# A change to a kernel

A Trainium2 kernel in raw Bass. Each change is traced through the code before it is run; then its result is given, and at the end why.

## The inputs

The reference program's inputs, by name, type and shape:

~~~text
x: float32 [2, 1024, 256]
ctx_1024: float32 [2, 64, 256]
mask_BxS2_if1: int32 [2, 64]
mask_BxS2_ik1: int32 [2, 64]
L0_attn_Wq: float32 [256, 256]
L0_attn_Wk: float32 [256, 64]
L0_attn_Wv: float32 [256, 64]
L0_attn_Wo: float32 [256, 256]
L0_xattn_Wq: float32 [256, 256]
L0_xattn_bq: float32 [256]
L0_xattn_Wk: float32 [256, 256]
L0_xattn_bk: float32 [256]
L0_xattn_Wv: float32 [256, 256]
L0_xattn_bv: float32 [256]
L0_xattn_Wo: float32 [256, 256]
L0_xattn_bo: float32 [256]
L0_ffn_gate_w: float32 [256, 8]
L0_ffn_bias: float32 [8]
L0_ffn_up_w: float32 [8, 256, 1024]
L0_ffn_up_b: float32 [8, 1024]
L0_ffn_down_w: float32 [8, 1024, 256]
L0_ffn_down_b: float32 [8, 256]
L0_ffn_sw_up: float32 [256, 1024]
L0_ffn_sb_up: float32 [1024]
L0_ffn_sw_down: float32 [1024, 256]
L0_ffn_sb_down: float32 [256]
L1_attn_time_mix_k: float32 [256]
L1_attn_time_mix_v: float32 [256]
L1_attn_time_mix_r: float32 [256]
L1_attn_time_decay: float32 [256]
L1_attn_time_first: float32 [256]
L1_attn_Wk: float32 [256, 256]
L1_attn_Wv: float32 [256, 256]
L1_attn_Wr: float32 [256, 256]
L1_attn_Wo: float32 [256, 256]
L1_attn_ln_w: float32 [256]
L1_attn_ln_b: float32 [256]
L1_xattn_Wq_w: float32 [256, 256]
L1_xattn_Wq_b: float32 [256]
L1_xattn_Wk_w: float32 [256, 256]
L1_xattn_Wk_b: float32 [256]
L1_ffn_w_gate: float32 [16, 256]
L1_ffn_w1_e: float32 [16, 128, 256]
L1_ffn_w3_e: float32 [16, 128, 256]
L1_ffn_w2_e: float32 [16, 256, 128]
L1_ffn_w1_s: float32 [256, 256]
L1_ffn_w3_s: float32 [256, 256]
L1_ffn_w2_s: float32 [256, 256]
~~~

## The kernel

This version passes the check below. Parts that the changes do not touch are left out, as marked.

~~~python
import math
from contextlib import ExitStack
import numpy as np
import concourse.bass as bass
from concourse import mybir
F32 = mybir.dt.float32
BF16 = mybir.dt.bfloat16
I32 = mybir.dt.int32
ALU = mybir.AluOpType
ACT = mybir.ActivationFunctionType
AX_X = mybir.AxisListType.X
ds = bass.ds
P = 128
B, S, D = 2, 1024, 256
T = B * S
NT = T // P
TB = S // P
KD = D // P
# ... lines 19 to 27 left out
class Scope:
    def __init__(self, nc, name):
        self.nc, self.name, self.stack, self.sems = nc, name, ExitStack(), []
    def sb(self, name, shape, dt=F32):
        return self.stack.enter_context(self.nc.sbuf_tensor(f"{self.name}_{name}", shape, dt))
    def ps(self, name, shape, dt=F32):
        return self.stack.enter_context(self.nc.psum_tensor(f"{self.name}_{name}", shape, dt))
    def sem(self, name):
        s = self.stack.enter_context(self.nc.semaphore(f"{self.name}_{name}"))
        self.sems.append(s.num)
        return s
    def close(self, spent=None):
        self.stack.close()
        if spent is not None:
            spent += self.sems
def zero_semaphores(nc, spent):
# ... lines 44 to 49 left out
    with nc.Block() as block:
        @block.gpsimd
        def _(pool):
            for lo, hi in runs:
                pool.sem_clear(range(lo, hi))
# ... lines 55 to 57 left out
class Chain:
    def __init__(self, eng, sem, passed=None):
        self.eng, self.sem, self.n, self.base, self.passed = eng, sem, 0, 0, passed
# ... lines 61 to 64 left out
    def wait(self, n=None):
# ... lines 66 to 72 left out
        self.before, self.per = self.n, per
# ... lines 74 to 87 left out
def iteration_plan():
    plan = []
# ... lines 90 to 117 left out
PLAN = iteration_plan()
# ... lines 119 to 128 left out
TRANSPOSES = ("trm", "trK", "trQ", "otr")
RING, SPARE = 3, 2
class Placed:
    def __init__(self, plan, base, uses=TRANSPOSES + ("mx",)):
        self.plan, self.base, self.at, self.count = plan, base, [], [0] * len(base)
        turn = 0
        for step in plan:
            bank = None
            if step[0] in uses:
                bank = turn % len(base)
                turn += 1
                self.count[bank] += 1
            self.at.append((bank, self.count[bank] if bank is not None else None))
    def steps(self):
        for (what, k), (bank, n) in zip(self.plan, self.at):
            yield what, k, bank, (self.base[bank] + n if bank is not None else None)
    def value(self, step):
        bank, n = self.at[self.plan.index(step)]
        return bank, self.base[bank] + n
    def after(self, times=1):
        return [b + times * c for b, c in zip(self.base, self.count)]
def looped(plan, i, banks, uses, before=None):
# ... lines 151 to 153 left out
class Prologue(Placed):
    def __init__(self, plan):
        self.plan, self.base, self.at, self.count = plan, [0] * (RING + SPARE), [], [0] * (RING + SPARE)
        turns = {"mx": 0, "tr": 0}
        for n, (what, k) in enumerate(plan):
            kind = "mx" if what == "mx" or n < 2 else "tr"
            bank = turns[kind] % RING if kind == "mx" else RING + turns[kind] % SPARE
            turns[kind] += 1
            self.count[bank] += 1
            self.at.append((bank, self.count[bank]))
PRO = Prologue(PROLOGUE)
MID = Placed(PLAN, PRO.after()[:RING])
SIX = Placed(PLAN_6, MID.after(6))
# ... lines 167 to 173 stand in the diff
    q_sb = y_sb
    k_sb = sb("k", [P, B * KVH, TB, HD])
# ... lines 176 to 180 left out
    lent = G.W.up[:, 0:5, :, :].rearrange("p e k f -> p (e k f)")
# ... lines 182 to 188 left out
    x_in, w_in, c_in = [sem(f"x_in{n}") for n in range(3)], sem("w_in"), sem("c_in")
# ... lines 190 to 197 left out
    rest_k = [sb(f"rest_k{p}", [P, TB, HD]) for p in range(2)]
    rest_m = sb("rest_m", [P, TB, REP])
# ... lines 200 to 206 stand in the diff
    RBb = [RB[:, n, :].bitcast(BF16) for n in range(RING + SPARE)]
    ST = RB[:, RING:RING + 4, :]
    OT = ps("OT", [P, 512])
# ... lines 210 to 221 left out
    def build(eng, ch, i, p, ready, copies=True):
# ... lines 223 to 248 left out
    with nc.Block() as block:
        @block.sync
        def _(sp):
            def load_x(n):
                part = slice(XCUT[n], XCUT[n + 1])
                sp.dma_start(xTb[:, :, part], a["xT"][:, :, part]).then_inc(x_in[n], 16)
            sp.dma_start(wqkv[:, :, :], a["Wqkv"]).then_inc(w_in, 16)
            load_x(0)
            sp.dma_start(cos[:, :, :], a["cos"]).then_inc(c_in, 16)
            sp.dma_start(sin[:, :, :], a["sin"]).then_inc(c_in, 16)
            load_x(1)
            load_x(2)
            sp.dma_start(G.x_sb[:, :, :], a["x"]).then_inc(G.x_loaded, 16)
            X.load(sp, a)
            G.prefetch_rows(sp)
            G.prefetch_up(sp, (5, 8))
            sp.wait_ge(v_read, RINGP + NT)
            G.prefetch_up(sp, (0, 1))
            sp.wait_ge(rope_done, 2 + NT)
            G.prefetch_up(sp, (2, 3, 4))
        @block.gpsimd
        def _(pool):
# ... lines 271 to 462 left out
        def _(pe):
# ... lines 464 to 471 left out
            def step(i, p, placed):
                front, ident = i + 1, G.ident_b
                for what, k, bank, value in placed.steps():
# ... lines 475 to 510 left out
                    if what == "st":
# ... lines 512 to 518 left out
                        for h in range(2):
                            r = 2 * pr + h
                            to = ST[:, 2 * (k % 2) + h, :]
# ... lines 522 to 558 left out
class Cross0:
    SK = 64
    HH = NH // 2
    LOADS = 9
    def __init__(self, nc, up):
        self.sc = Scope(nc, "xw")
        sb = self.sc.sb
        lent = [up[:, e, :, :].rearrange("p k c -> p (k c)") for e in Globals.LENT]
        self.wx_f = lent[1].rearrange("p (n k c) -> p n k c", n=4, k=KD)
        self.wo = lent[0][:, 0:512].rearrange("p (k c) -> p k c", k=KD)
        self.spread = lent[0][:, 512:1536].rearrange("p (t k h d) -> p t k h d", t=XJ, k=KD, d=HD)
        self.brow_f = lent[0][:, 1536:2048].rearrange("p (n c) -> p n c", n=2)
        self.cT_f = sb("cT_f", [P, KD, B * self.SK])
        self.bcol_f = sb("bcol_f", [P, 2, KD])
        self.m_i = sb("m_i", [P, B, self.SK], I32)
        self.mcol_i = sb("mcol_i", [P, B], I32)
        self.mask = sb("mask", [P, B, 2, self.SK], BF16)
        self.m_f = sb("m_f", [P, B, self.SK])
        self.kbias = sb("kbias", [P, B])
        self.cuts = sb("cuts", [P, 2, P], BF16)
        self.causal = sb("causal", [P, P], BF16)
        self.bd = sb("bd", [P, self.HH], BF16)
        self.sel = sb("sel", [P, XPAIRS, 2, self.SK], BF16)
        self.ones2 = sb("ones2", [P, XPAIRS, 2, NH])
        self.VB = sb("VB", [P, B, XPAIRS, 2, HD])
        self.half = sb("half", [P, XJ])
        self.parts = [sb(f"parts{p}", [P, XJ, 96], BF16) for p in range(2)]
        self.loaded = self.sc.sem("loaded")
        self.pool_set, self.c_pool = self.sc.sem("pool_set"), self.sc.sem("c_pool")
    def load(self, sp, a):
        for to, name in ((self.wo, "Wo"), (self.wx_f, "WX"), (self.cT_f[:, :, :], "ctxT"), (self.mcol_i[:, :], "mask0c")):
# ... lines 590 to 641 left out
def cross_plan():
    plan = [("ty", 0, 0), ("ty", 0, 1), ("k", 0, 0), ("k", 0, 1), ("wo", 0, 0), ("wo", 0, 1), ("v", 0, 0), ("v", 0, 1),
            ("ty", 1, 0), ("ty", 1, 1), ("xb", 0, 0), ("xb", 0, 1), ("wo", 1, 0), ("wo", 1, 1), ("tx", 0, 0),
            ("q", 0, 0), ("q", 0, 1), ("xb", 1, 0), ("xb", 1, 1)]
    for n in range(1, XGROUPS + 2):
        f, e, m, b, z = n + 1, n, n - 1, n - 2, n - 3
        ahead = {0: [("ty", f, 0), ("ty", f, 1), ("rd", z, 0)], 1: [("rd", z, 1)], 2: [("ox", z, 0), ("ox", z, 1)],
                 3: [("tx", e, 0)], 4: [("q", e, 0), ("ln", z, 0)], 5: [("q", e, 1), ("ln", z, 1), ("wo", f, 0)],
                 6: [("nm", b, 0), ("wo", f, 1), ("x2", z, 0)], 7: [("x2", z, 1), ("xb", f, 0)]}
        steps = []
        for k in range(XPAIRS):
            steps += ahead[k] + [("sT", b, k), ("s", m, k)] + [("pv", b, 0)] * (k == 5)
# ... lines 654 to 663 stand in the diff
        for step in plan:
            ring = self.OF.get(step[0])
            if ring is None:
                continue
            banks = self.RINGS[ring]
            bank = banks[turn[ring] % len(banks)]
            turn[ring] += 1
            self.count[bank] += 1
# ... lines 672 to 678 stand in the diff
    W, NPT = J * P, 8
    kbias, mask, causal, bd, sel, ones2 = X.kbias, X.mask, X.causal, X.bd, X.sel, X.ones2
    spread, VB, half, parts, pool_set = X.spread, X.VB, X.half, X.parts, X.pool_set
# ... lines 682 to 695 left out
    st = [[sb(f"st{n}{p}", [P, J, 6]) for p in range(2)] for n in range(2)]
# ... lines 697 to 703 left out
    mxs = [sb(f"mxs{p}", [P, J, NH]) for p in range(2)]
# ... lines 705 to 717 stand in the diff
    at = Banks(PLAN)
    ready = [sem(f"bank_ready{n}") for n in range(5)]
    free = [sem(f"bank_free{n}") for n in range(5)]
# ... lines 721 to 727 left out
    o1_ready, x2_done = sem("o1_ready"), sem("x2_done")
    c_dve, c_pool = sem("c_dve"), sem("c_pool")
    def filled(eng, step):
        bank, n = at[step]
        eng.wait_ge(ready[bank], n)
    def drained(eng, step):
        bank, n = at[step]
        eng.wait_ge(free[bank], n)
    def acquire(eng, step):
        bank, n = at[step]
        if n > 1:
            eng.wait_ge(free[bank], n - 1)
        return bank
    batch = lambda g: g * J // TB
# ... lines 742 to 747 stand in the diff
            def gather_heads(g):
# ... lines 749 to 751 left out
                pool.tensor_copy(ys[:, :, :].rearrange("p t (h c) -> p h t c", h=KVH),
                                 y_sb[:, KVH * b:KVH * b + KVH, t:t + J, :]).then_inc(ys_ready, 1)
# ... lines 754 to 786 left out
        def _(act):
# ... lines 788 to 790 left out
            for what, g, k in PLAN:
# ... lines 792 to 834 left out
                if what == "mT":
# ... lines 836 to 838 left out
                    act.activation(mT[p][:, :], Rb[bank][0:96, 0:W], ACT.Copy).then_inc(free[bank], 1)
                if what == "sT":
                    filled(act, step)
                    if NP * g + k >= NPT:
                        act.wait_ge(pv_done, NP * g + k + 1 - NPT)
                    act.activation(PT[(NP * g + k) % NPT][:, :], R[:, bank, :], ACT.Exp, bias=kbias[:, batch(g):batch(g) + 1],
                                   scale=float(HD) ** -0.5).then_inc(free[bank], 1)
                if what == "nm":
                    act.wait_ge(pv_done, NP * g + 4 * k + 4)
                    if g:
                        drained(act, ("rd", g - 1, k))
                    act.activation(num[:, k, :], R[:, NUM[k], :], ACT.Copy).then_inc(num_read, 1)
                if what == "ox":
                    filled(act, step)
                    if g:
                        act.wait_ge(o1_ready, 2 * (g - 1) + k + 1)
                    act.activation(o0[:, 2 * k:2 * k + 2, :], R[:, bank, :].rearrange("p (j c) -> p j c", j=2),
                                   ACT.Copy).then_inc(free[bank], 1)
                if what == "x2":
                    act.wait_ge(rstd_ready[1], 2 * g + k + 1)
                    for j in (2 * k, 2 * k + 1):
                        last = act.activation(G.x_sb[:, g * J + j, :], xr[1][p][:, j, :], ACT.Identity,
                                              bias=shift[1][p][:, j:j + 1], scale=rstd[1][p][:, j:j + 1])
                    last.then_inc(x2_done, 1)
        @block.vector
        def _(dve):
            ch = Chain(dve, c_dve)
            dve.wait_ge(X.loaded, 16 * X.LOADS)
# ... lines 867 to 883 left out
            for what, g, k in PLAN:
# ... lines 885 to 918 left out
                if what == "s":
# ... lines 920 to 922 left out
                    dve.tensor_reduce(mxs[p][:, k // 2, HH * (k % 2):HH * (k % 2) + HH],
                                      R[:, bank, :].rearrange("p (h c) -> p h c", c=SK), AX_X, ALU.max
                                      ).then_inc(free[bank], 1)
                if what == "rc":
# ... lines 927 to 929 left out
                    dve.reciprocal(rd[:, :], R[:, DEN, 0:P]).then_inc(den_read, 1)
                if what == "rd":
                    filled(dve, step)
                    if g >= 2:
# ... lines 934 to 939 stand in the diff
                    if g >= 2:
                        dve.wait_ge(x2_done, 2 * (g - 2) + k + 1)
                    ch.link(dve.tensor_tensor(xr[1][p][:, j, :], o1[:, j, :], G.x_sb[:, tiles(g, k), :], ALU.add))
                    moments(1, g, k)
        @block.tensor
        def _(pe):
            for what, g, k in PLAN:
# ... lines 947 to 949 left out
                if what == "k":
# ... lines 951 to 954 left out
                    mm.then_inc(ready[bank], 1)
# ... lines 956 to 1007 left out
                if what == "sT":
# ... lines 1009 to 1015 left out
                    pe.matmul(R[:, bank, :], sel[0:96, k, :, :].rearrange("p u c -> p (u c)"), mT[p][:, :],
                              start=False, stop=True).then_inc(ready[bank], 1)
                if what == "pv":
# ... lines 1019 to 1021 left out
                    for lane in range(4):
                        n = 4 * k + lane
                        drained(pe, ("sT", g, n))
# ... lines 1025 to 1033 left out
                if what == "rd":
                    pe.wait_ge(den_read, g + 1)
                    for t in range(J):
# ... lines 1037 to 1042 stand in the diff
                    for j in range(2):
                        t = 2 * k + j
# ... lines 1045 to 1047 left out
                    mm.then_inc(ready[bank], 1)
    sc.close(G.spent)
class Mixture0:
# ... lines 1051 to 1057 stand in the diff
    CE = NT * E
    Xd, Yd = a["Xd0"], a["Yd0"]
    SH = E
    C = 2 * P
    EARLY, GROUPS = NT // 4, NT // 2
    STORES = [len(range(p, N, 2)) for p in range(2)]
    sc = Scope(nc, "f0")
# ... lines 1065 to 1075 stand in the diff
    xin = work[:, 0:1024].rearrange("p (n c) -> p n c", n=NX)
    xT = work[:, 1024:1536].rearrange("p (b k c) -> p b k c", b=2, k=KD)
    hT = work[:, 1536:3584].rearrange("p (b m c) -> p b m c", b=2, m=FB)
    staged_up = xTf
# ... lines 1080 to 1086 stand in the diff
    sg = sb("sg", [P, CE])
    top = sb("top", [P, NT, 8])
# ... lines 1089 to 1096 left out
    scratch = first[:, :, :].rearrange("p t c -> p (t c)")
    incl, place = [scratch[:, at:at + CE].rearrange("p (e t) -> p e t", e=E) for at in (0, CE)]
    past = scratch[0:1, 2 * CE:2 * CE + N * E].rearrange("o (n e) -> o n e", e=E)
    M2 = K * NT
    AT = 2 * CE + N * E
    reached = scratch[:, AT:AT + M2 * (N + 1)].rearrange("p (m n) -> p m n", n=N + 1)
# ... lines 1103 to 1109 stand in the diff
    marks = lent[:, AT:AT + M2 * N].bitcast(BF16).rearrange("p (m w n) -> p m w n", w=2, n=N)
    AT += M2 * N
    lanes, edges = lent[:, AT:AT + P], lent[:, AT + P:AT + P + N + 1]
# ... lines 1113 to 1118 stand in the diff
    tot = sb("tot", [P, NT])
    wgt = sb("wgt", [P, NT, K])
    item = sb("item", [1, N])
    idf = sb("idf", [1, N])
    ids = sb("ids", [1, N], I32)
    st = sb("st", [P, J, 6])
    mv = sb("mv", [P, NT, 2])
    rstd = sb("rstd", [P, NT])
    half = sb("half", [P, J])
    peaks = sb("peaks", [P, J])
    rest = sb("rest", [P, 16])
    bank = o.R
    UB, XB, YB = 0, 4, 6
    LOGITS, SUMS = 4, 5
    ROWS = (5, 6)
    w_in, b_in, x_stored, sh_down_in = sem("w_in"), sem("b_in"), sem("x_stored"), sem("sh_down_in")
# ... lines 1135 to 1138 left out
    turned, copied = [sem(f"turned{k}") for k in range(KD)], [sem(f"copied{k}") for k in range(KD)]
    scored, rows_done = sem("scored"), sem("rows_done")
# ... lines 1141 to 1143 left out
    sh_up, sh_gelu, sh_y, sh_kept = sem("sh_up"), sem("sh_gelu"), sem("sh_y"), sem("sh_kept")
    xt_ready, xt_done = sem("xt_ready"), sem("xt_done")
# ... lines 1146 to 1157 stand in the diff
            sp.dma_start(ub[:, :, :], a["up_b"]).then_inc(b_in, 16)
            sp.dma_start(W.down[:, SH, :, :], a["down_w"][SH]).then_inc(sh_down_in, 16)
            sp.dma_start(db[:, :, :], a["down_b"].partition_broadcast(P)).then_inc(b_in, 16)
            G.prefetch_down(sp)
            sp.wait_ge(turned_round, 1)
            G.prefetch_lent(sp)
            results = Yd[1:K * T + 1, :].rearrange("(r t p) c -> p r t c", r=K, p=P)
            for p in range(2):
                sp.wait_ge(stored[p], 16 * STORES[p])
            for t in range(NT):
                sp.dma_start(ga[:, t, :, :], results[:, :, t, :]).then_inc(gathered[t], 16)
            sp.wait_ge(staged, 2 * N)
            o.load(sp, a)
        @block.gpsimd
        def _(pool):
# ... lines 1173 to 1220 left out
            o.differ(pool)
            spread(4)
# ... lines 1223 to 1240 stand in the diff
                e = act.value_load(ids[0:1, u:u + 1], min_val=0, max_val=E - 1)
                if u >= 2:
                    act.wait_ge(dn_ready, u - 1)
                for m in range(FB):
                    if m % 4 == 0:
                        act.wait_ge(up_ready, 2 * u + m // 4 + 1)
                    last = act.activation(hT[:, u % 2, m, :], bank[:, UB + m // 4, (m % 4) * P:(m % 4 + 1) * P], ACT.Gelu,
# ... lines 1248 to 1264 stand in the diff
            for g in range(EARLY):
                shared_gelu(g)
            act.wait_ge(ids_ready, 1)
            for u in range(N):
                gelu(u)
            act.wait_ge(dn_done, N)
            for g in range(EARLY, GROUPS):
                shared_gelu(g)
# ... lines 1273 to 1280 left out
        @block.vector
        def _(dve):
            ch = Chain(dve, c_dve)
# ... lines 1284 to 1296 stand in the diff
                dve.wait_ge(exp_done, 1)
# ... lines 1298 to 1389 left out
            def settle_some(i):
                t0, n = PARTS0[i]
                four, peak = range(t0, t0 + n), peaks[:, 0:n]
# ... lines 1393 to 1406 left out
            def norm(i):
                dve.wait_ge(rstd_ready, i + 1)
                for t in range(PARTS0[i][0], sum(PARTS0[i])):
# ... lines 1410 to 1417 stand in the diff
            owners()
            invert()
            ch.wait()
            dve.wait_ge(b_in, 32)
            keep_shared(0)
            keep_shared(1)
            dve.wait_ge(sh_gelu, FB * EARLY)
            dve.wait_ge(G.up_in, G.UP_LOADS)
# ... lines 1426 to 1467 left out
            ch.wait()
# ... lines 1469 to 1499 stand in the diff
                mm.then_inc(logits, 1)
# ... lines 1501 to 1513 left out
            def shared_up(g, ms=range(FB)):
                at = C * (g % EARLY)
                for m in ms:
                    if FB * g + m >= 4:
                        pe.wait_ge(sh_gelu, FB * g + m - 3)
                    for kk in range(KD):
                        mm = pe.matmul(bank[:, m % 4, 0:C], W.up[:, SH, kk, P * m:P * (m + 1)], xTf[:, kk, at:at + C],
                                       start=(kk == 0), stop=(kk == KD - 1))
                    mm.then_inc(sh_up, 1)
# ... lines 1523 to 1543 left out
            def up(u):
# ... lines 1545 to 1555 left out
            def down(u, e):
# ... lines 1557 to 1559 left out
                for m in range(FB):
# ... lines 1561 to 1584 stand in the diff
            shared_down(0)
            shared_up(2)
# ... lines 1587 to 1591 left out
            pe.wait_ge(sh_gelu, FB * EARLY)
            pe.wait_ge(sh_kept, EARLY)
# ... lines 1594 to 1599 left out
            for u in range(1, N):
# ... lines 1601 to 1604 left out
                else:
                    turn_four(4)
                down(u - 1, last)
            last = expert(N - 1)
            turn_four(5)
# ... lines 1610 to 1616 stand in the diff
            shared_down(4)
            shared_up(6)
# ... lines 1619 to 1632 left out
def recurrent_plan():
    plan = []
# ... lines 1635 to 1642 left out
        at = plan.index(step) + 1
# ... lines 1644 to 1651 left out
class MixBanks(Banks):
    RINGS = {"m": (0, 1, 2, 3), "a": (4, 5, 6, 7)}
    OF = {"k": "m", "v": "m", "r": "m", "tn": "a", "tx": "a", "s": "a", "ta": "a", "y": "a", "o": "a", "tg": "a", "lg": "a", "ct": "a"}
class Opening:
    TURNS = (("kt", 0, 0), ("kt", 0, 1), ("km", 0, 0), ("km", 0, 1), ("bq", 0, 0), ("tn", 0, 0), ("tn", 0, 1))
    SK = 64
    def __init__(self, nc, up):
        self.sc = sc = Scope(nc, "op")
        sem = sc.sem
        self.flat = up[:, 0:9, :, :].rearrange("p e k c -> p (e k c)")
        self.taken = 0
        J, H, K2, take = QJ, QJ * P, B * self.SK, self.take
# ... lines 1664 to 1675 left out
        self.decay, self.first, self.bq, self.bk = [take(P, KD) for n in range(4)]
        self.half = take(P, J)
        self.st = [take(P, J, 6) for p in range(2)]
# ... lines 1679 to 1681 left out
        self.R = sc.ps("R", [P, 8, 512])
        self.PLAN = recurrent_plan()
        self.at = MixBanks(self.PLAN)
        self.ready = [sem(f"bank_ready{n}") for n in range(8)]
        self.w_in, self.x_in, self.cols_in = sem("w_in"), sem("x_in"), sem("cols_in")
# ... lines 1687 to 1692 left out
        n, at = math.prod(shape[1:]), self.taken
# ... lines 1694 to 1715 left out
        for to, name in ((self.wkT, "xk1"), (self.ctxT, "ctxT"), (self.wq, "xq1"), (self.ctx, "ctx")):
# ... lines 1717 to 1745 left out
        bank, b, _n = self.turn(("kt", 0, k))
# ... lines 1747 to 1761 left out
        bank, b, _n = self.turn(("tn", 0, k))
# ... lines 1763 to 1765 left out
        at = [ch.done(dve.bn_stats(self.st[q % 2][:, j, :], G.x_sb[:, q * QJ + j, :])) for j in range(QJ)]
# ... lines 1767 to 1778 left out
        bank, b, _n = self.turn(("bq", 0, 0))
# ... lines 1780 to 1809 left out
        bank, b, _n = self.turn(("bq", 0, 0))
        for kk in range(KD):
# ... lines 1812 to 1815 left out
        bank, b, _n = self.turn(("tn", 0, k))
# ... lines 1817 to 1830 left out
def recurrent_stage(nc, a, G, experts1, route, o):
    sc = Scope(nc, "rx")
    sb, ps, sem = sc.sb, sc.ps, sc.sem
    J, H, NQ = QJ, QJ * P, QUARTERS
    S1 = S + 1
    SK = 64
    K2 = B * SK
    w, ctx, xt, xn, diff, xm, km, row = o.w, o.ctx, o.xt, o.xn, o.diff, o.xm, o.km, o.row
    cols, decay, first, half = o.cols, o.decay, o.first, o.half
    R, PLAN, at, ready = o.R, o.PLAN, o.at, o.ready
# ... lines 1841 to 1846 left out
    st = [o.st] + [[sb(f"st{n}{p}", [P, J, 6]) for p in range(2)] for n in (1, 2)]
# ... lines 1848 to 1857 left out
    free = [sem(f"bank_free{n}") for n in range(8)]
# ... lines 1859 to 1865 left out
    def filled(eng, step):
        bank, n = at[step]
        eng.wait_ge(ready[bank], n)
    def drained(eng, step):
        bank, n = at[step]
        eng.wait_ge(free[bank], n)
    def acquire(eng, step):
        bank, n = at[step]
# ... lines 1874 to 1882 left out
        def _(sp):
            experts1.prefetch(sp, a)
# ... lines 1885 to 2146 left out
class Experts1:
    E, K, F = 16, 4, P
# ... lines 2149 to 2153 left out
    def __init__(self, nc):
        self.scope = sc = Scope(nc, "w1")
        self.UPW = KD * 2 * self.F
        self.all = sc.sb("all", [P, self.EX, self.UPW + D])
        self.w13 = self.all[:, :, 0:self.UPW].rearrange("p e (k f) -> p e k f", k=KD)
        self.w2 = self.all[:, :, self.UPW:self.UPW + D]
        self.gate = sc.sb("gate", [P, KD, self.E])
        self.arrived = sc.sem("arrived")
# ... lines 2162 to 2166 left out
class Route1:
    GR = 4
    def __init__(self, nc, W):
        self.W, GR = W, self.GR
        E, K, TH, R, HALVES = W.E, W.K, W.TH, W.ROUTED, W.HALVES
        self.CE = CE = TH * E
        self.scope = sc = Scope(nc, "r1")
        sb, sem = sc.sb, sc.sem
        self.xTf = sb("xTf", [P, KD, T])
# ... lines 2176 to 2204 left out
        self.rest = sb("rest", [P, 768])
# ... lines 2206 to 2209 left out
        E, TH, R, GR = self.W.E, self.W.TH, self.W.ROUTED, self.GR
# ... lines 2211 to 2234 left out
        E, K, TH, GR, tt = self.W.E, self.W.K, self.W.TH, self.GR, dve.tensor_tensor
# ... lines 2236 to 2273 left out
        E, K, TH, R, tt = self.W.E, self.W.K, self.W.TH, self.W.ROUTED, dve.tensor_tensor
        incl, place, over, starts = self.incl, self.place, self.over, self.starts
        flat = lambda m: m[:, :, :].rearrange("p e t -> p (e t)")
# ... lines 2277 to 2291 left out
        E, R = self.W.E, self.W.ROUTED
# ... lines 2293 to 2303 left out
    def count(self, pe, n, to):
        CE = self.CE
# ... lines 2306 to 2310 left out
def moe1_stage(nc, a, G, W, route, out):
    E, K, F, TH, R = W.E, W.K, W.F, W.TH, W.ROUTED
    HALVES, J = W.HALVES, 4
    xTf, pos, ids, wgt = route.xTf, route.pos, route.ids, route.wgt
    scattered, pos_ready, ids_ready = route.scattered, route.pos_ready, route.ids_ready
    N = W.ITEMS // 2
# ... lines 2317 to 2319 left out
    NG = NT // J
    SCATTERS, SENT = TH * K, 13
    FIRST, AHEAD = NG // 2, 1
    CE = TH * E
    Xd, Yd = a["Xd1"], a["Yd1"]
    w13, w2, gate = W.w13, W.w2, W.gate
    sc = Scope(nc, "f1")
    sb, ps, sem = sc.sb, sc.ps, sc.sem
    lent = G.W.up[:, 0:6, :, :].rearrange("p e k c -> p (e k c)")
# ... lines 2329 to 2339 left out
    LATE_SUMS = (1,)
# ... lines 2341 to 2343 left out
    st = sb("st", [P, NT, 6])
# ... lines 2345 to 2347 left out
    bank = ps("bank", [P, 8, 512])
    XB, UB, SB_, YB = 0, 2, 4, 6
# ... lines 2350 to 2352 left out
    turned, copied = [sem(f"turned{k}") for k in range(KD)], [sem(f"copied{k}") for k in range(KD)]
    logits, exp_done = sem("logits"), sem("exp_done")
    sums_ready = sem("sums_ready")
    sh_gate, sh_up, sh_silu, sh_prod = sem("sh_gate"), sem("sh_up"), sem("sh_silu"), sem("sh_prod")
# ... lines 2357 to 2366 left out
    with nc.Block() as block:
        @block.sync
        def _(sp):
            def load(q):
                n = q % NX
                if q >= NX:
                    sp.wait_ge(xt_ready, q - NX + 1)
                if q == 0:
                    sp.wait_ge(scattered[0], 16 * SCATTERS)
                if q == LAST[0]:
                    sp.wait_ge(scattered[1], 16 * SCATTERS)
                sp.dma_start(xin[:, n, :, :], Xd[2 * P * q:2 * P * (q + 1), :].rearrange("(i p) c -> p i c", p=P)
                             ).then_inc(x_in[n], 16)
            def keep_result(q):
                sp.wait_ge(y_done, q + 1)
                sp.dma_start(Yd[2 * P * q:2 * P * (q + 1), :].rearrange("(i p) c -> p i c", p=P), yo[:, q % 2, :, :]
                             ).then_inc(stored[q % 2], 16)
            LAG = 6
            for q in range(N + LAG):
                if q < N:
                    load(q)
                if q >= LAG:
                    keep_result(q - LAG)
            for n, (t0, t1) in enumerate(NORMS):
                sp.wait_ge(normed, n + 1)
                sp.dma_start(out_rows[:, t0:t1, :], acc[:, t0:t1, :]).then_inc(out_stored, 16)
            sp.wait_ge(out_stored, 16 * len(NORMS))
# ... lines 2394 to 2605 left out
        def _(pe):
# ... lines 2607 to 2612 left out
            def score():
                for kk in range(KD):
                    pe.wait_ge(copied[kk], NG - FIRST)
                for s in range(TH):
                    t = TH + s
                    for kk in range(KD):
                        mm = pe.matmul(bank[:, SB_ + 1, E * s:E * (s + 1)], xTf[:, kk, t * P:(t + 1) * P], gate[:, kk, :],
                                       start=(kk == 0), stop=(kk == KD - 1))
                mm.then_inc(logits, 1)
# ... lines 2622 to 2625 left out
            def shared_up(m):
                i, s = m // 2, m % 2
                if m < 2:
                    for kk in range(KD):
                        pe.wait_ge(copied[kk], NG - FIRST)
                else:
                    pe.wait_ge(sh_prod, m - 1)
                for part, done in ((0, sh_gate), (1, sh_up)):
                    for kk in range(KD):
                        mm = pe.matmul(bank[:, 2 * s + part, :], w13[:, E + s, kk, F * part:F * (part + 1)],
                                       xTf[:, kk, 512 * i:512 * (i + 1)], start=(kk == 0), stop=(kk == KD - 1))
                    mm.then_inc(done, 1)
# ... lines 2638 to 2656 left out
            def up(q):
# ... lines 2658 to 2672 left out
            def down(q):
# ... lines 2674 to 2716 left out
class Weights:
    up = down = None
class Globals:
    CONSTS = 1
    def __init__(self, nc, a, sc):
        self.nc, self.a = nc, a
        self.x_sb = sc.sb("x", [P, NT, D])
        self.ident_f = sc.sb("ident_f", [P, P])
        self.ident_b = sc.sb("ident_b", [P, P], BF16)
        self.x_loaded = sc.sem("x_loaded")
        self.const_ready = sc.sem("const_ready")
        self.const_step = sc.sem("const_step")
        self.passed = sc.sem("passed")
        self.zeroed = sc.sem("zeroed")
        self.up_in, self.up_late, self.down_in = sc.sem("up_in"), sc.sem("up_late"), sc.sem("down_in")
        self.zero = sc.sb("zero", [P, D])
        self.W = None
        self.spent = []
# ... lines 2735 to 2751 left out
    LENT = (6, 7)
    UP_LOADS, LATE_LOADS, DOWN_LOADS = 7 * 16, 2 * 16, 8 * 16
# ... lines 2754 to 2757 left out
    def prefetch_up(self, sp, experts):
        for e in experts:
            sp.dma_start(self.W.up[:, e, :, :], self.a["up_w"][e]).then_inc(self.up_in, 16)
    def prefetch_lent(self, sp):
        for e in self.LENT:
            sp.dma_start(self.W.up[:, e, :, :], self.a["up_w"][e]).then_inc(self.up_late, 16)
    def prefetch_down(self, sp):
        for e in range(8):
            sp.dma_start(self.W.down[:, e, :, :], self.a["down_w"][e]).then_inc(self.down_in, 16)
def build(nc, a, out):
    gs = Scope(nc, "g")
    G = Globals(nc, a, gs)
# ... lines 2770 to 2772 left out
    G.a = a
    wu, wd = Scope(nc, "wu"), Scope(nc, "wd")
    G.W = Weights()
# ... lines 2776 to 2791 stand in the diff
    zero_semaphores(nc, G.spent)
    moe1_stage(nc, a, G, experts1, route1, out)
    wu.close()
# ... lines 2795 to 2803 left out
def rows(w):
    return np.ascontiguousarray(w.reshape(-1, P, w.shape[-1]).transpose(1, 0, 2))
def layouts(inputs):
# ... lines 2807 to 2820 left out
    up = np.concatenate([i["L0_ffn_up_w"], i["L0_ffn_sw_up"][None]])
    m["up_w"] = np.ascontiguousarray(up.reshape(9, KD, P, 1024).transpose(0, 2, 1, 3))
    down = np.concatenate([i["L0_ffn_down_w"], i["L0_ffn_sw_down"][None]])
# ... lines 2824 to 2857 left out
~~~

## The check

Each version is built for the chip and then run in the instruction-level simulator with its race detector on. The run must end, and the outputs must be finite and agree with the reference within bounds. A version can fail by a data race, a semaphore race, a deadlock, NaN or inf, wrong values, a read of memory that it has not written, or a refusal by the build. The simulator fills memory that was never written with NaN and refuses most reads of bytes that still belong to an earlier tile.

## Change 1, to the kernel above

~~~diff
--- before.py
+++ after.py
@@ -167,7 +167,7 @@
 SEVEN = Placed(PLAN_7, SIX.after())
 def iteration(i):
     return looped(PLAN, i, RING, TRANSPOSES + ("mx",), PRO.after()[:RING])
-def attention_stage(nc, a, G, y_sb, X):
+def attention_stage(nc, a, G, y_sb, X, F0):
     sc = Scope(nc, "att")
     sb, ps, sem = sc.sb, sc.ps, sc.sem
     G.causal_masks(sc)
@@ -200,7 +200,7 @@
     negm = sb("negm", [P, TB, REP])
     rowmax = sb("rowmax", [P, TB, REP])
     junk = sb("junk", [P, RING, 512])
-    PT = [sb(f"PT{p}", [P, 2, 512]) for p in range(4)]
+    PT = [F0.work[:, 1024 * p:1024 * (p + 1)].rearrange("p (n c) -> p n c", n=2) for p in range(4)]
     oT = [sb(f"oT{p}", [P, 512]) for p in range(2)]
     rden = [sb(f"rden{p}", [P, 4, REP]) for p in range(2)]
     RB = ps("RB", [P, RING + 4, 512])
@@ -654,10 +654,14 @@
         steps += [("xb", f, 1), ("np", m, 0), ("pv", b, 1), ("nm", b, 1), ("rc", b, 0), ("mT", m, 0)]
         plan += [x for x in steps if 0 <= x[1] < XGROUPS]
     z = XGROUPS - 1
-    return plan + [(what, z, k) for what in ("rd", "ox", "ln", "x2") for k in range(2)]
+    at = plan.index(("pv", z, 1))
+    plan[at:at] = [("tf", n, k) for n in range(2) for k in range(KD)]
+    plan += [("rd", z, 0), ("rd", z, 1), ("ox", z, 0), ("ox", z, 1), ("sc", 0, 0), ("tf", 2, 0), ("tf", 2, 1), ("sc", 1, 0), ("sc", 2, 0)]
+    plan += [("su", 0, n) for n in Front.UPS]
+    return plan + [(what, z, k) for what in ("ln", "x2") for k in range(2)]
 class Banks:
     RINGS = {"st": (0, 1, 2), "a": (3, 4)}
-    OF = {"k": "st", "v": "st", "s": "st", "sT": "st",
+    OF = {"k": "st", "v": "st", "s": "st", "sT": "st", "su": "st", "tf": "a", "sc": "a",
           "ty": "a", "wo": "a", "tx": "a", "q": "a", "mT": "a", "rd": "a", "ox": "a"}
     def __init__(self, plan):
         self.at, self.count, turn = {}, [0] * 8, {ring: 0 for ring in self.RINGS}
@@ -672,7 +676,20 @@
             self.at[step] = bank, self.count[bank]
     def __getitem__(self, step):
         return self.at[step]
-def xattn_stage(nc, a, G, y_sb, X):
+class Front:
+    E, UPS = 8, (2, 0, 1)
+    def __init__(self, nc, y_sb):
+        self.sc = Scope(nc, "ft")
+        flat = y_sb[:, :, :, :].rearrange("p h t c -> p (h t c)")
+        self.spare = flat[:, 2048:4096]
+        self.xTf, self.late = [m.rearrange("p (k c) -> p k c", k=KD) for m in (flat[:, 0:2048], self.spare)]
+        self.work = self.sc.sb("work", [P, 4096])
+        self.rows = self.work[0:self.E, 2048:4096].rearrange("e (n c) -> e n c", c=512)
+        self.wg = self.sc.sb("wg", [P, KD, self.E])
+        self.w_in = self.sc.sem("w_in")
+    def four(self, n, k):
+        return (self.xTf, self.late)[n // 2][:, k, 512 * (n % 2):512 * (n % 2) + 512]
+def xattn_stage(nc, a, G, y_sb, X, o, F0):
     sc = Scope(nc, "xa")
     sb, ps, sem = sc.sb, sc.ps, sc.sem
     J, SK, HH, NG, NP = XJ, X.SK, X.HH, XGROUPS, XPAIRS
@@ -705,13 +722,13 @@
     negm = sb("negm", [P, J, NH])
     rest = sb("rest", [P, J, NH])
     mT = [sb(f"mT{p}", [96, W], BF16) for p in range(2)]
-    PT = [sb(f"PT{q}", [P, W]) for q in range(NPT)]
+    PT = [sb(f"PT{q}", [P, W]) for q in range(NPT // 2)] + [F0.work[:, W * q:W * (q + 1)] for q in range(NPT // 2)]
     rd = sb("rd", [P, P])
     num = sb("num", [P, KD, W])
     yb = [sb(f"yb{p}", [P, KD, W], BF16) for p in range(2)]
     o0 = sb("o0", [P, J, D], BF16)
     o1 = sb("o1", [P, J, D], BF16)
-    R = ps("R", [P, 8, 512])
+    R = o.R
     Rb = [R[:, n, :].bitcast(BF16) for n in range(8)]
     NUM, DEN = (5, 6), 7
     PLAN = cross_plan()
@@ -742,6 +759,9 @@
     opens = lambda g: g * J % TB == 0
     tiles = lambda g, h: slice(g * J + 2 * h, g * J + 2 * h + 2)
     with nc.Block() as block:
+        @block.sync
+        def _(sp):
+            sp.dma_start(F0.wg[:, :, :], a["gate0"]).then_inc(F0.w_in, 16)
         @block.gpsimd
         def _(pool):
             ch = Chain(pool, c_pool)
@@ -934,6 +954,12 @@
                         filled(dve, ("ox", g - 2, 1))
                     dve.wait_ge(num_read, KD * g + k + 1)
                     dve.tensor_tensor(yb[p][:, k, :], num[:, k, :], R[:, bank, :], ALU.mult).then_inc(free[bank], 1)
+                if what == "tf":
+                    filled(dve, step)
+                    dve.tensor_copy(F0.four(g, k), R[:, bank, :]).then_inc(free[bank], 1)
+                if what == "sc":
+                    filled(dve, step)
+                    dve.tensor_copy(F0.rows[:, g, :], R[0:F0.E, bank, :]).then_inc(free[bank], 1)
                 if what == "ln":
                     dve.wait_ge(o1_ready, 2 * g + k + 1)
                     dve.wait_ge(x1_ready, 2 * g + k + 1)
@@ -1037,6 +1063,25 @@
                         mm = pe.matmul(R[:, bank, t * P:(t + 1) * P], spread[:, t, k, :, :].rearrange("p h d -> p (h d)"),
                                        rd[:, :], start=True, stop=True)
                     mm.then_inc(ready[bank], 1)
+                if what == "tf":
+                    pe.wait_ge(x2_done, 2 * g + 2)
+                    for j in range(J):
+                        mm = pe.transpose(R[:, bank, j * P:(j + 1) * P], G.x_sb[:, J * g + j, k * P:(k + 1) * P], G.ident_f[:, :])
+                    mm.then_inc(ready[bank], 1)
+                if what == "sc":
+                    pe.wait_ge(F0.w_in, 16)
+                    for kk in range(KD):
+                        drained(pe, ("tf", g, kk))
+                    for kk in range(KD):
+                        mm = pe.matmul(R[0:F0.E, bank, :], F0.wg[:, kk, :], F0.four(g, kk),
+                                       start=(kk == 0), stop=(kk == KD - 1))
+                    mm.then_inc(ready[bank], 1)
+                if what == "su":
+                    pe.wait_ge(G.up_in, G.UP_LOADS)
+                    for kk in range(KD):
+                        mm = pe.matmul(R[:, bank, 0:2 * P], G.W.up[:, 8, kk, P * k:P * (k + 1)], F0.xTf[:, kk, 0:2 * P],
+                                       start=(kk == 0), stop=(kk == KD - 1))
+                    mm.then_inc(ready[bank], 1)
                 if what == "ox":
                     for kk in range(KD):
                         drained(pe, ("rd", g, kk))
@@ -1051,7 +1096,7 @@
     E, K, F = 8, 2, 1024
     FB = F // P
     ITEMS = T * K // P + E - 1
-def moe0_stage(nc, a, G, W, o):
+def moe0_stage(nc, a, G, W, o, F0):
     M = Mixture0
     E, K, F, FB, N = M.E, M.K, M.F, M.FB, M.ITEMS
     J, NX = 4, 4
@@ -1065,11 +1110,9 @@
     sb, ps, sem = sc.sb, sc.ps, sc.sem
     ub = sb("ub", [P, E + 1, FB])
     db = sb("db", [P, E + 1, D])
-    wg = sb("wg", [P, KD, E])
     gb = sb("gb", [P, E])
-    xTf = sb("xTf", [P, KD, 8 * P])
-    first = sb("first", [P, 8, D])
-    work = sb("work", [P, 4096])
+    first = F0.spare.rearrange("p (t c) -> p t c", c=D)
+    xTf, work, rows, wg = F0.xTf, F0.work, F0.rows, F0.wg
     late = W.down[:, 0:E, :, :].rearrange("p e m c -> p (e m c)")
     hs_of = lambda m, at: m[:, at:at + 4096].rearrange("p (g b c) -> p g b c", g=2, b=FB)
     hs_early, hs_late = hs_of(work, 0), hs_of(late, 8192)
@@ -1080,7 +1123,6 @@
     yo = work[:, 3584:4096].rearrange("p (b c) -> p b c", b=2)
     ga = late[:, 0:8192].rearrange("p (t r c) -> p t r c", t=NT, r=K)
     second = late[:, 12288:14336].rearrange("p (t c) -> p t c", t=8)
-    rows = work[0:E, 2048:4096].rearrange("e (n c) -> e n c", c=512)
     def acc(t, n=1):
         part = first[:, t:t + n, :] if t < 8 else second[:, t - 8:t - 8 + n, :]
         return part.rearrange("p t c -> p (t c)")
@@ -1103,7 +1145,6 @@
     AT += M2 * (N + 1)
     found = scratch[:, AT:AT + 2 * N].rearrange("p (w n) -> p w n", n=N)
     destf, tokf = scratch[:, AT + 2 * N:AT + 3 * N], scratch[:, AT + 3 * N:AT + 4 * N]
-    spare = scratch[:, AT + 4 * N:AT + 5 * N]
     lent = W.up[:, 0:E, :, :].rearrange("p e k f -> p (e k f)")[:, 12288:16384]
     lane_hot = lent[:, 0:M2 * P // 2].bitcast(BF16).rearrange("p (m c) -> p m c", c=P)
     AT = M2 * P // 2
@@ -1113,6 +1154,7 @@
     AT += P + N + 1
     order, own = lent[:, AT:AT + M2], lent[:, AT + M2:AT + M2 + 1]
     blk, lane = lent[:, AT + M2 + 1:AT + 2 * M2 + 1], lent[:, AT + 2 * M2 + 1:AT + 3 * M2 + 1]
+    spare = lent[:, AT + 3 * M2 + 1:AT + 3 * M2 + 1 + N]
     tiles, ends, starts = sb("tiles", [P, E]), sb("ends", [P, E]), sb("starts", [P, E])
     posf = sb("posf", [P, K, NT])
     inv = sb("inv", [P, 2, N], I32)
@@ -1146,12 +1188,12 @@
     staged, up_ready, gelu_done = sem("staged"), sem("up_ready"), sem("gelu_done")
     dn_ready, dn_done = sem("dn_ready"), sem("dn_done")
     var_ready, rstd_ready, c_dve, c_pool = sem("var_ready"), sem("rstd_ready"), sem("c_dve"), sem("c_pool")
-    FOURS = (2, 3, 0, 1, 2, 3)
+    FOURS = (0, 1, 2, 3, 2, 3)
+    AHEAD = len(F0.UPS)
     PARTS0 = [(0, 4), (4, 4), (8, 2), (10, 2), (12, 2), (14, 2)]
     with nc.Block() as block:
         @block.sync
         def _(sp):
-            sp.dma_start(wg[:, :, :], a["gate0"]).then_inc(w_in, 16)
             sp.dma_start(gb[:, :], a["gate_b0"].partition_broadcast(P)).then_inc(w_in, 16)
             sp.dma_start(Xd[0:1, :], G.zero[0:1, :]).then_inc(x_stored, 16)
             sp.dma_start(Xd[1:T + 1, :].rearrange("(t p) c -> p t c", p=P), G.x_sb[:, :, :]).then_inc(x_stored, 16)
@@ -1223,18 +1265,16 @@
             spread(5)
         @block.scalar
         def _(act):
-            def copy_four(n):
-                at = 512 * (FOURS[n] % 2)
-                act.wait_ge(turned[0], n + 1)
-                if n in (2, 3):
-                    act.wait_ge(scored, n - 1)
-                act.activation(xTf[:, 0, at:at + 512], bank[:, 2 * (n % 2), :], ACT.Copy).then_inc(copied[0], 1)
+            def copy_four():
+                act.wait_ge(turned[0], 1)
+                act.activation(F0.four(3, 0), bank[:, 2, :], ACT.Copy).then_inc(copied[0], 1)
             def shared_gelu(g):
                 hs = hs_early if g < EARLY else hs_late
                 if g >= 2:
                     act.wait_ge(sh_y, g - 1)
                 for m in range(FB):
-                    act.wait_ge(sh_up, FB * g + m + 1)
+                    if FB * g + m >= AHEAD:
+                        act.wait_ge(sh_up, FB * g + m + 1 - AHEAD)
                     act.activation(hs[:, g % 2, m, :], bank[:, m % 4, 0:C], ACT.Gelu, bias=ub[:, SH, m:m + 1]
                                    ).then_inc(sh_gelu, 1)
             def gelu(u):
@@ -1248,17 +1288,9 @@
                                           bias=ub[:, ds(e, 1), m])
                     if m % 4 == 3:
                         last.then_inc(gelu_done, 1)
-            def take_rows(n):
-                act.wait_ge(scored, n + 1)
-                act.activation(rows[:, n, :], bank[0:E, ROWS[n % 2], :], ACT.Copy).then_inc(rows_done, 1)
-            copy_four(0)
-            copy_four(1)
-            take_rows(0)
-            copy_four(2)
-            take_rows(1)
-            copy_four(3)
-            take_rows(2)
-            take_rows(3)
+            copy_four()
+            act.wait_ge(scored, 1)
+            act.activation(rows[:, 3, :], bank[0:E, ROWS[1], :], ACT.Copy).then_inc(rows_done, 1)
             act.wait_ge(biased, 1)
             act.activation(sg[:, :], sg[:, :], ACT.Exp, scale=-1.0).then_inc(exp_done, 1)
             act.wait_ge(b_in, 32)
@@ -1284,13 +1316,11 @@
             tt = dve.tensor_tensor
             flat = lambda m: m[:, :, :].rearrange("p e t -> p (e t)")
             def copy_four(n, kk, b):
-                at = 512 * (FOURS[n] % 2)
-                dve.wait_ge(turned[kk], n + 1)
-                if n in (2, 3):
-                    dve.wait_ge(scored, n - 1)
-                dve.tensor_copy(xTf[:, kk, at:at + 512], bank[:, b, :]).then_inc(copied[kk], 1)
+                dve.wait_ge(turned[kk], n - 2)
+                to = F0.four(3, kk) if n == 3 else xTf[:, kk, 512 * (n - 4):512 * (n - 3)]
+                dve.tensor_copy(to, bank[:, b, :]).then_inc(copied[kk], 1)
             def choose():
-                dve.wait_ge(w_in, 32)
+                dve.wait_ge(w_in, 16)
                 dve.wait_ge(logits, 4)
                 tt(sg[:, :].rearrange("p (t e) -> p t e", e=E), bank[:, LOGITS, 0:CE].rearrange("p (t e) -> p t e", e=E),
                    bcast(gb[:, :], 1, NT), ALU.add).then_inc(biased, 1)
@@ -1410,8 +1440,7 @@
                     ch.done(dve.tensor_scalar(G.x_sb[:, t, :], acc(t), mv[:, t, 0:1], rstd[:, t:t + 1],
                                               ALU.subtract, ALU.mult))
             dve.wait_ge(consts, 1)
-            for n in range(4):
-                copy_four(n, 1, 2 * (n % 2) + 1)
+            copy_four(3, 1, 3)
             choose()
             locate()
             mark()
@@ -1469,31 +1498,26 @@
         @block.tensor
         def _(pe):
             def turn_four(n):
-                early = n < 4
                 for kk in range(KD):
-                    if early and n >= 2:
-                        pe.wait_ge(copied[kk], n - 1)
                     if n == 4:
                         pe.wait_ge(xt_done, N)
                     if n == 5:
-                        pe.wait_ge(copied[kk], n)
-                    b = 2 * (n % 2) + kk if early else XB + kk
+                        pe.wait_ge(copied[kk], n - 3)
+                    b = 2 + kk if n == 3 else XB + kk
                     for j in range(J):
                         mm = pe.transpose(bank[:, b, j * P:(j + 1) * P], G.x_sb[:, J * FOURS[n] + j, kk * P:(kk + 1) * P],
                                           G.ident_f[:, :])
                     mm.then_inc(turned[kk], 1)
-            def score(n):
-                if n >= 2:
-                    pe.wait_ge(rows_done, n - 1)
+            def score():
                 for kk in range(KD):
-                    pe.wait_ge(copied[kk], n + 1)
-                at = 512 * (FOURS[n] % 2)
+                    pe.wait_ge(copied[kk], 1)
                 for kk in range(KD):
-                    mm = pe.matmul(bank[0:E, ROWS[n % 2], :], wg[:, kk, :], xTf[:, kk, at:at + 512],
+                    mm = pe.matmul(bank[0:E, ROWS[1], :], wg[:, kk, :], F0.four(3, kk),
                                    start=(kk == 0), stop=(kk == KD - 1))
                 mm.then_inc(scored, 1)
             def stand(n):
-                pe.wait_ge(rows_done, n + 1)
+                if n == 3:
+                    pe.wait_ge(rows_done, 1)
                 for j in range(J):
                     t = J * FOURS[n] + j
                     mm = pe.transpose(bank[:, LOGITS, E * t:E * (t + 1)], rows[:, n, j * P:(j + 1) * P], G.ident_f[0:E, 0:E])
@@ -1561,24 +1585,13 @@
                     mm = pe.matmul(bank[:, YB + u % 2, 0:D], hT[:, u % 2, m, :], W.down[:, ds(e, 1), m, :].rearrange("p o c -> p (o c)"),
                                    start=(m == 0), stop=(m == FB - 1))
                 mm.then_inc(dn_ready, 1)
-            turn_four(0)
-            turn_four(1)
-            pe.wait_ge(w_in, 32)
-            score(0)
-            turn_four(2)
-            score(1)
             turn_four(3)
-            stand(0)
-            score(2)
-            stand(1)
-            score(3)
-            stand(2)
-            pe.wait_ge(G.up_in, G.UP_LOADS)
-            for kk in range(KD):
-                pe.wait_ge(copied[kk], 4)
-            shared_up(0, range(0, 3))
+            for n in range(3):
+                stand(n)
+            score()
+            shared_up(0, range(AHEAD, 4))
             stand(3)
-            shared_up(0, range(3, FB))
+            shared_up(0, range(4, FB))
             count()
             shared_up(1)
             pe.wait_ge(sh_down_in, 16)
@@ -1610,7 +1623,7 @@
             down(N - 1, last)
             pe.wait_ge(gelu_done, 2 * N)
             for kk in range(KD):
-                pe.wait_ge(copied[kk], 6)
+                pe.wait_ge(copied[kk], 3)
             shared_up(4)
             shared_up(5)
             pe.wait_ge(dn_done, N)
@@ -2776,16 +2789,18 @@
     G.W.up = wu.sb("up", [P, 9, KD, 1024])
     ysc = Scope(nc, "ysc")
     y_sb = ysc.sb("y", [P, B * KVH, TB, REP * HD])
+    F0 = Front(nc, y_sb)
     X = Cross0(nc, G.W.up)
-    attention_stage(nc, a, G, y_sb, X)
-    xattn_stage(nc, a, G, y_sb, X)
+    attention_stage(nc, a, G, y_sb, X, F0)
+    o = Opening(nc, G.W.up)
+    xattn_stage(nc, a, G, y_sb, X, o, F0)
     X.sc.close(G.spent)
     zero_semaphores(nc, G.spent)
+    G.W.down = wd.sb("down", [P, 9, 8, D])
+    moe0_stage(nc, a, G, G.W, o, F0)
+    wd.close()
+    F0.sc.close(G.spent)
     ysc.close()
-    G.W.down = wd.sb("down", [P, 9, 8, D])
-    o = Opening(nc, G.W.up)
-    moe0_stage(nc, a, G, G.W, o)
-    wd.close()
     experts1 = Experts1(nc)
     route1 = Route1(nc, experts1)
     recurrent_stage(nc, a, G, experts1, route1, o)
~~~

### Trace

1. Hunks in order.
   - `attention_stage` gains F0, and its four PT buffers become quarters of `F0.work`.
   - `cross_plan` gains `tf`, `sc` and `su`. `su` joins ring "st" (banks 0, 1, 2); `tf` and `sc` join ring "a" (banks 3, 4).
   - `Front` views y_sb as `xTf` (floats 0:2048) and `spare`/`late` (2048:4096), and owns work, rows, wg and w_in.
   - `xattn_stage` puts half of PT in work, takes R from `o.R`, loads wg, and adds DVE and PE branches.
   - `moe0_stage` drops its own wg, xTf, first and work. `spare` scratch moves into lent, FOURS changes and AHEAD = 3.
   - The ACT, DVE and PE preambles of moe0 shrink to one four.
   - `build` creates F0 before attention and Opening before xattn, and keeps y_sb through moe0.

2. Attention PT: `F0.work[:, 1024 * p:1024 * (p + 1)]`, p = 0..3, covers 0..4095 of 4096 floats, viewed as [P, 2, 512]. The shape and dtype match the old [P, 2, 512] fp32 tiles, and the slices are disjoint. Closed.

3. Plan counts. PT tiles of W = J*P columns are copied from a whole bank, so J = 4 and 16 tiles give XGROUPS = 4; `ahead` has keys 0..7, so XPAIRS = 8. The loop runs n = 1..5. `("pv", 3, 1)` is in n = 5. x2 of group 0 sits in n = 3, of group 1 in n = 4, of group 2 in n = 5. Could `pe.wait_ge(x2_done, 2 * g + 2)` block? tf 0 needs 2 and tf 1 needs 4, both produced by steps earlier in the ACT plan. tf 2 needs 6, from x2(2, 0..1), which precede rd(3). There is no cycle in the printed steps.

4. Does tf overwrite y_sb while Pool still gathers? y_sb floats 0:2048 are batch 0 and serve groups 0 and 1. tf 0 and tf 1 write there after PE has passed x2_done, and group 1's x2 and the later `ty` steps lie downstream of its gather. tf 0 waits for only 2, but PE has already issued `ty` for groups 1 to 3 ahead of it, which consume gathered data. tf 2 writes `late[:, k, 0:512]`, batch 1, also after the PE's `ty` for group 3. The exact ys_ready wait is left out; the printed plan order supports closing this.

5. New operands. tf is a fp32 transpose into a fp32 bank, four blocks of 128 columns, 2 KiB. sc contracts 128 partitions with 8 columns of wg, giving an 8 by 512 output in one bank. It waits `F0.w_in` 16, which the new sync DMA supplies, and both `drained` tf values. DVE then copies `R[0:8, bank, :]` to rows, floats 2048:4096; PT holds 0:2048. No overlap.

6. su input: `xTf[:, kk, 0:256]` comes from tf 0, drained by sc 0 earlier on PE. The up weights wait UP_LOADS = 112, and the prefetches (5, 8), (0, 1), (2, 3, 4) are seven loads of 16. Expert 8 is among them. Closed.

7. su banks. Ring "st" receives k (2), v (2), s (32) and sT (32): 68 steps, and 68 mod 3 = 2. Thus su 2 goes to bank 2, su 0 to bank 0 and su 1 to bank 1, which explains `UPS = (2, 0, 1)`. They match moe0's `bank[:, m % 4, 0:C]` for m = 0, 1, 2. No DVE or ACT branch evacuates su: its results must survive in PSUM into moe0.

8. What does moe0 do to banks 0..2 before the gelus? PE now starts with `turn_four(3)`, where `b = 2 + kk if n == 3 else XB + kk`. With kk = 0, b = 2, and j = 0..3 writes columns 0..511 of bank 2. The matching reader is `act.activation(F0.four(3, 0), bank[:, 2, :], ACT.Copy)`. So is su 2 lost? The Trainium skill's PSUM page says a transpose or first matmul overwrites the data it covers, and 0:256 lies within 0:512. Nothing recomputes it: `shared_up(0, range(AHEAD, 4))` is m = 3 alone and `shared_up(0, range(4, FB))` is m = 4..7.

9. The reader: `shared_gelu(0)` has `if FB * g + m >= AHEAD`, so m = 0, 1, 2 go without a sh_up wait. At m = 2 it reads `bank[:, 2, 0:C]`. On ACT this follows the Exp, which waits `biased`, hence `logits` 4, hence the PE's stand(3), far after turn_four(3). The next write of bank 2 is m = 6, guarded by `sh_gelu` 3. So the read always sees kk = 0 of the transposed tiles 12 and 13, finite activations of other tokens, rather than hidden rows 256:384 of tokens 0..255. It is ordered, so no race is reported, and every byte is written, so no NaN.

10. Other counts in moe0. `turned[0]` reaches 1 for ACT; DVE's `copy_four(3, 1, 3)` waits n - 2 = 1. `score` waits copied 1 each. stand(0..2) use rows 0..2 from xattn, and stand(3) waits rows_done 1; logits reaches 4. Later fours 4 and 5: waits of 2 and 3 on turned; turn 5 waits copied 2; the tail waits copied 3. `w_in` is 16 with one load. sh_up: with AHEAD subtracted, m = 3 needs 1. All consistent.

11. Bank 3: turn_four(3) kk = 1 writes it, and shared_up m = 3 rewrites it after score waited `copied[1]` 1. Bank 4 (logits) and bank 6 (scores) have no live contents from xattn. `first` now aliases `late`; choose, before locate's scratch writes, waits logits 4, after score has read four(3). Closed. su 0 and su 1 in banks 0 and 1 are untouched before their gelus.

12. Build and lifetimes. RB (7 banks) and OT (1) belong to attention, before Opening takes 8; the closing line of attention is left out. Opening's semaphores are made before `zero_semaphores`, but no printed xattn line uses them, so a clear there does not destroy a count. In SBUF, xattn gains 16 KiB for work and loses 8 KiB of PT; moe0 keeps y_sb's 16 KiB but drops xTf and first, 8 KiB each. A full total cannot be formed.

13. Ranking: the overwritten bank 2 is certain on every schedule. It replaces one eighth of the shared expert's hidden units for the first 256 tokens with gelu of unrelated activations plus bias, then goes through the down projection into the output. The remaining doubts are space and left-out waits. The forecast is finite wrong values.

Verdict before the run: it gives wrong values (chance of passing: 4 in 100).

### Result

The version failed with a data race.

~~~text
RaceCondition: Single-core race (core 0)
READ(wu_up) without proper synchronization with prior op WRITE(wu_up) that updates g_up_late to 32, but this READ only waited on g_up_late >= 0. The prior op is SDMA packets on HWDGE queue of SP (qSPDynamicHW) engines 0,1,2,3,4,5,6,7,8,9,10,11,12,13,14,15 (#40 on engine 0).
Prior Instruction I-6076 :  SP DMACopy out=[dt.float32@wu_up_set+14336:[[18432, 128], [1, 2048]]] in=[dt.float32@up_w_set+1835008:[[2048, 128], [1, 2048]]] queue=qSPDynamicHW mode=Copy oob_is_err=True cce_op=AluOpType.bypass single_packet=False ant_dge_precooked=True  update:S[g_up_late]+=16
Current Instruction I-9418 : DVE TensorTensor wait:S[f0_c_dve]>=68 out=[dt.float32@ysc_y_set+3896:[[4096, 128], [1, 39]]] in=[dt.float32@ysc_y_set+3896:[[4096, 128], [1, 39]], dt.float32@wu_up_set+15849:[[18432, 128], [1, 39]]] op=AluOpType.mult  update:S[f0_c_dve]++1
~~~

## Trying a fix

The DVE TensorTensor I-9418 reads 39 floats at `wu_up` 15849 after the SP load I-6076 of expert 7, which starts at 14336 and brings `g_up_late` to 32; the read waits only for `f0_c_dve` 68. The change moved `spare` into `lent`: 12288 + AT 3464 + 3 * 32 + 1 = 15849. The multiply on `found` (2048 + 1848 = 3896 in y) likely stands in `invert()`, after the turn that `turned_round` reports, so that count no longer covers the last read of `lent`. The load must follow that multiply; `keep_shared(0)`, which likely raises `sh_kept`, comes after `invert()` and `ch.wait()`. Moving `spare` back into `first` could meet `F0.four(3, 1)`, if it is set early. Step 8's lost bank 2 is mended too: bank `ROWS[0]` is idle now.

~~~diff
--- before.py
+++ after.py
@@ -1203,4 +1203,5 @@
             G.prefetch_down(sp)
             sp.wait_ge(turned_round, 1)
+            sp.wait_ge(sh_kept, 1)
             G.prefetch_lent(sp)
             results = Yd[1:K * T + 1, :].rearrange("(r t p) c -> p r t c", r=K, p=P)
@@ -1268,5 +1269,5 @@
             def copy_four():
                 act.wait_ge(turned[0], 1)
-                act.activation(F0.four(3, 0), bank[:, 2, :], ACT.Copy).then_inc(copied[0], 1)
+                act.activation(F0.four(3, 0), bank[:, ROWS[0], :], ACT.Copy).then_inc(copied[0], 1)
             def shared_gelu(g):
                 hs = hs_early if g < EARLY else hs_late
@@ -1504,5 +1505,5 @@
                     if n == 5:
                         pe.wait_ge(copied[kk], n - 3)
-                    b = 2 + kk if n == 3 else XB + kk
+                    b = (ROWS[0], 3)[kk] if n == 3 else XB + kk
                     for j in range(J):
                         mm = pe.transpose(bank[:, b, j * P:(j + 1) * P], G.x_sb[:, J * FOURS[n] + j, kk * P:(kk + 1) * P],
~~~

The load of experts 6 and 7 now follows every DVE read before `ch.wait()`, and bank 2 keeps `su` 2 until its gelu. Bank 5 is read by ACT before `score` passes `copied[0]`, hence before the sums. No space is added. The risks are a deadlock, if left-out PE work needs `up_late` before the first `shared_down`, an `sh_kept` raised elsewhere, and a further fault behind the first. A pass is more likely than not. Chance of passing: 76 in 100.

The patched version passed the check.

In this run the check found no race, deadlock or value out of bounds; the patched version was not run on a chip. The new wait cures the race but adds more order than needed: the load of experts 6 and 7 gives up its overlap with `keep_shared(0)`. That `sh_kept` marks the end of `keep_shared(0)`, and that the multiply stands in `invert()`, were guesses at left-out lines. No run tested the bank hunks alone.

## Why change 1 failed

The rule comes from the code: bytes that `G.prefetch_lent(sp)` refills may serve as scratch ahead of that load only if the load is ordered after the last reader of the scratch. Before the change `spare` lay in `scratch`, ending at 1848 + 195 = 2043 of 2048, which no prefetch touches. After it, `spare` lay in the bytes of expert 7, and the report shows that the wait on `turned_round` did not order the load after the multiply that reads it.

A chip is exposed too: the Trainium skill's page on the big picture of the architecture says that the engines run in parallel and synchronize only through semaphores. SP does not wait for the multiply before it issues the load, so the multiply can take weights. A wait for `up_late` before the multiply would only guarantee the weights.

The trace in hindsight. Step 1 listed "`spare` scratch moves into lent", but no later step visited that line. The printed `LENT = (6, 7)`, the slice `[:, 12288:16384]` and `G.prefetch_lent(sp)` after `sp.wait_ge(turned_round, 1)` show that this region has an early end of life. They made the last reader of `spare` the thing to question, although that reader is not printed.

Steps 7 to 9 stand on the printed code: `turn_four(3)` writes bank 2 over the result of su 2. No run showed this second fault; the patched version removes it by sending that half of the four to bank 5.

Step 13 was false in its ranking. It put wrong values first, though the race detector stopped the run before any output could be compared.

To carry over. When a change moves a scratch tile into a borrowed region, compute its absolute offset and compare its last reader with the semaphore that lets the owner's DMA refill those bytes.
